# A change to a kernel

A Trainium2 kernel in Tile for eight cores. Each change is traced through the code before it is run; then its result is given, and at the end why.

## The inputs

From the reference program:

~~~python
kernel_name = 'mk_prb_d1_jaxref_r4_c800f6'
_drawn_inputs = setup_float32
def setup_float32(seed: int=0):
    np.random.seed(seed)
    _w = jnp.asarray
    def _L0_attn_setup():
        import jax, jax.numpy as jnp
        import numpy as np
        B, S, D = (2, 512, 256)
        N_HEADS, N_KV_HEADS = (16, 4)
        HEAD_DIM = D // N_HEADS
        KV_GROUPS = N_HEADS // N_KV_HEADS
        ROPE_BASE = 10000.0
        def _apply_rope(t, cos, sin):
            t1, t2 = jnp.split(t, 2, axis=-1)
            return jnp.concatenate([t1 * cos - t2 * sin, t1 * sin + t2 * cos], axis=-1)
        key = jax.random.key(0)
        ks = jax.random.split(key, 5)
        s = 0.02
        return {'x': jax.random.normal(ks[0], (B, S, D), dtype=jnp.float32), 'wq': jax.random.normal(ks[1], (D, D), dtype=jnp.float32) * s, 'wk': jax.random.normal(ks[2], (D, N_KV_HEADS * HEAD_DIM), dtype=jnp.float32) * s, 'wv': jax.random.normal(ks[3], (D, N_KV_HEADS * HEAD_DIM), dtype=jnp.float32) * s, 'wo': jax.random.normal(ks[4], (D, D), dtype=jnp.float32) * s}
    _L0_attn_in = _L0_attn_setup()
    def _L0_ffn_setup():
        import jax, jax.numpy as jnp
        import numpy as np
        B, N, D = (4, 512, 256)
        SPARSITY = 0.01
        key = jax.random.key(0)
        k1, k2, k3 = jax.random.split(key, 3)
        x = jax.random.normal(k1, (B, N, D), dtype=jnp.float32)
        spatial = jax.random.normal(k2, (D, D), dtype=jnp.float32) * 0.02
        freq = jnp.fft.fft(spatial, axis=-1)
        k = int(D * SPARSITY)
        mag = jnp.abs(freq)
        kth = jax.lax.top_k(mag, k)[0][:, -1:]
        w_sparse = jnp.where(mag >= kth, freq, 0.0 + 0j)
        bias = jax.random.normal(k3, (D,), dtype=jnp.float32) * 0.01
        return {'x': x, 'w_freq_real': jnp.real(w_sparse).astype(jnp.float32), 'w_freq_imag': jnp.imag(w_sparse).astype(jnp.float32), 'bias': bias}
    _L0_ffn_in = _L0_ffn_setup()
    _d = {'L0_attn_x': _L0_attn_in['x'], 'L0_attn_wq': _L0_attn_in['wq'], 'L0_attn_wk': _L0_attn_in['wk'], 'L0_attn_wv': _L0_attn_in['wv'], 'L0_attn_wo': _L0_attn_in['wo'], 'L0_ffn_w_freq_real': _L0_ffn_in['w_freq_real'], 'L0_ffn_w_freq_imag': _L0_ffn_in['w_freq_imag'], 'L0_ffn_bias': _L0_ffn_in['bias']}
    _x0 = _d['L0_attn_x']
    _d['L0_attn_x'] = jax.random.normal(jax.random.fold_in(jax.random.key(0), 1), (2, 2048, 256), dtype=_x0.dtype)
    del _x0
    return _d
def setup_float32(seed=0):
    import zlib
    import numpy as np
    out = dict(_drawn_inputs(seed))
    spreads = {}
    factors = {'L0_attn_wq': 8.0,
     'L0_attn_wk': 8.0,
     'L0_attn_wv': 8.0,
     'L0_attn_wo': 8.0,
     'L0_ffn_bias': 27.383}
    for name, (base, spread) in spreads.items():
        noise = np.random.default_rng([zlib.crc32(name.encode()), seed]).standard_normal(out[name].shape)
        drawn = base * np.exp(spread * noise) if base else spread * noise
        out[name] = jnp.asarray(drawn.astype(out[name].dtype))
    for name, factor in factors.items():
        out[name] = (out[name] * factor).astype(out[name].dtype)
    return out
def setup_inputs():
    return {k: jnp.asarray(v).astype(jnp.bfloat16) for k, v in setup_float32(0).items()}
~~~

## The kernel

This version passes the check below.

~~~python
import numpy as np
import ml_dtypes
from concourse import bass, mybir
F32 = mybir.dt.float32
BF = mybir.dt.bfloat16
HF = mybir.dt.float16
ACT = mybir.ActivationFunctionType
ALU = mybir.AluOpType
SHIFT = 12.0
def input_shard_spec():
    return {"L0_attn_x": ("core_a", None, None)}
def _tables():
    S = 2048
    d = np.arange(32)
    inv = 1.0 / 10000.0 ** (np.arange(8) / 8.0)
    pos = np.arange(S)
    cs = np.zeros((128, S))
    for kv in range(4):
        for dd in range(16):
            a = pos * inv[dd % 8]
            cs[kv * 32 + dd] = np.cos(a)
            cs[kv * 32 + 16 + dd] = np.sin(a) * (1.0 if dd < 8 else -1.0)
    csq = np.stack([cs[:, j::4] for j in range(4)])
    n = np.arange(256)
    ang = 2 * np.pi * np.outer(n, n) / 256.0
    dft = np.stack([np.cos(ang), np.sin(ang), -np.sin(ang)])
    p = np.arange(128)
    i = np.arange(32)
    mask = np.stack([(4 * i[None, :] + j >= p[:, None]) for j in range(4)]).astype(np.float32)
    half = np.array([0, 1, 1, 0])[(p % 32) // 8]
    dup = (
        (p[:, None] // 32 == p[None, :] // 32)
        & (p[:, None] % 8 == p[None, :] % 8)
        & (half[:, None] == half[None, :])
    ).astype(np.float32)
    ident = np.eye(128)
    sel = np.zeros((128, 4))
    for kv in range(4):
        sel[kv * 32 + 16, kv] = 1.0
    b = lambda a: np.ascontiguousarray(a.astype(ml_dtypes.bfloat16))
    h = lambda a: np.ascontiguousarray(a.astype(np.float16))
    small = np.concatenate([dup, ident, cs[:, 0:512]], axis=1)
    smallb = np.concatenate([ident, sel], axis=1)
    return h(cs), h(np.concatenate([csq, mask], axis=2)), b(dft), h(small), b(smallb)
def kernel(tc, ins, outs):
    nc = tc.nc
    out = outs[0]
    x = ins["L0_attn_x"]
    cs_np, csq_np, dft_np, small_np, smallb_np = _tables()
    cs_d = nc.inline_tensor(cs_np, name="cs_tab")
    csq_d = nc.inline_tensor(csq_np, name="csq_tab")
    dft_d = nc.inline_tensor(dft_np, name="dft_tab")
    small_d = nc.inline_tensor(small_np, name="small_tab")
    smallb_d = nc.inline_tensor(smallb_np, name="smallb_tab")
    j = nc.scalar.partition_id() % 4
    NG = 3
    groups = [list(range(8))]
    with tc.sbuf_pool(name="const", bufs=1) as cp, tc.sbuf_pool(name="work", bufs=3) as wp, tc.sbuf_pool(
        name="pt", bufs=3
    ) as pp, tc.psum_pool(name="ps", bufs=2) as ps, tc.psum_pool(name="pacc", bufs=1) as pa, tc.psum_pool(
        name="pmisc", bufs=1
    ) as pm:
        ET = mybir.EngineType
        sched = tc.manual_schedule(engines={ET.PE, ET.Activation, ET.DVE, ET.Pool, ET.SP})
        sched.__enter__()
        xt = cp.tile([128, 16, 256], BF, name="xt")
        xv = x[0].rearrange("(t p) d -> p t d", p=128)
        small = cp.tile([128, 768], HF, name="small")
        smallb = cp.tile([128, 132], BF, name="smallb")
        wq = cp.tile([128, 2, 256], BF, name="wq")
        wk = cp.tile([128, 2, 64], BF, name="wk")
        wv = cp.tile([128, 2, 64], BF, name="wv")
        cs = cp.tile([128, 1536], HF, name="cs")
        csqm = cp.tile([128, 544], HF, name="csqm")
        csq, mask = csqm[:, 0:512], csqm[:, 512:544]
        xo = cp.tile([128, 4, 256], BF, name="xo")
        bias = cp.tile([1, 256], BF, name="bias")
        ones = cp.tile([1, 128], BF, name="ones")
        dft = cp.tile([128, 3, 2, 256], BF, name="dft")
        wf = cp.tile([128, 2, 2, 256], BF, name="wf")
        vaug = cp.tile([128, 16, 4, 32], BF, name="vaug")
        woe = cp.tile([128, 4, 256], BF, name="woe")
        nsh = cp.tile([128, 1], F32, name="nsh")
        mhalf = cp.tile([128, 4], F32, name="mhalf")
        warm = cp.tile([128, 1], F32, name="warm")
        wz = cp.tile([128, 512], BF, name="wz")
        xov = x[0].rearrange("(c i j) d -> i c j d", j=4, i=128)
        def load_xo(c0, c1):
            nc.scalar.dma_start(
                out=xo[:, c0:c1],
                in_=xov[:, c0:c1, bass.ds(j, 1), :].rearrange("i c a d -> i c (a d)"),
            )
        load_xo(0, 1)
        nc.sync.dma_start(out=xt[:, 0:2, :], in_=xv[:, 0:2, :])
        nc.sync.dma_start(out=xt[:, 2:4, :], in_=xv[:, 2:4, :])
        nc.sync.dma_start(out=small[:], in_=small_d[:, :])
        nc.sync.dma_start(out=wk[:], in_=ins["L0_attn_wk"].rearrange("(k p) n -> p k n", p=128))
        nc.sync.dma_start(out=wq[:], in_=ins["L0_attn_wq"].rearrange("(k p) n -> p k n", p=128))
        nc.gpsimd.memset(nsh[:], -SHIFT)
        nc.scalar.activation(warm[:], nsh[:], ACT.Exp, scale=0.0)
        nc.scalar.dma_start(out=csqm[:], in_=csq_d[bass.ds(j, 1), :, :].rearrange("a p n -> p (a n)"))
        nc.sync.dma_start(out=wv[:], in_=ins["L0_attn_wv"].rearrange("(k p) n -> p k n", p=128))
        load_xo(1, 4)
        for c in range(1, 4):
            nc.sync.dma_start(out=xt[:, 4 * c : 4 * c + 4, :], in_=xv[:, 4 * c : 4 * c + 4, :])
        nc.sync.dma_start(out=cs[:], in_=cs_d[:, 512:2048])
        nc.sync.dma_start(out=smallb[:], in_=smallb_d[:, :])
        for a in range(3):
            nc.sync.dma_start(out=dft[:, a], in_=dft_d[a].rearrange("(k p) n -> p k n", p=128))
        nc.sync.dma_start(out=wf[:, 0], in_=ins["L0_ffn_w_freq_real"].rearrange("(k p) n -> p k n", p=128))
        nc.sync.dma_start(out=wf[:, 1], in_=ins["L0_ffn_w_freq_imag"].rearrange("(k p) n -> p k n", p=128))
        nc.sync.dma_start(out=bias[:], in_=ins["L0_ffn_bias"].rearrange("(a n) -> a n", a=1))
        nc.gpsimd.memset(wz[:], 0.0)
        nc.gpsimd.memset(mhalf[:], -0.5)
        nc.gpsimd.memset(ones[:], 1.0)
        nc.vector.memset(vaug[:, :, :, 16:32], 1.0)
        wps = ps.tile([128, NG, 512], F32, name="S")
        for i in range(10):
            nc.tensor.matmul(wps[:, 0], lhsT=wz[:, 0:128], rhs=wz[:], start=True, stop=True)
        dup = small[:, 0:128]
        ident = small[:, 128:256]
        cs0 = small[:, 256:768]
        identb = smallb[:, 0:128]
        sel = smallb[:, 128:132]
        wke = cp.tile([128, 2, 4, 2, 16], BF, name="wke")
        wqe = cp.tile([128, 2, 16, 2, 16], BF, name="wqe")
        def wdup(dst, src, n):
            for k in range(2):
                nc.scalar.copy(
                    dst[:, k],
                    src[:, k].rearrange("p (h d) -> p h d", d=16).unsqueeze(2).broadcast_to([128, n, 2, 16]),
                )
        xnT = cp.tile([128, 2, 2048], HF, name="xnT")
        xnTo = cp.tile([128, 2, 512], HF, name="xnTo")
        KT = cp.tile([128, 2048], HF, name="KT")
        QT = cp.tile([128, 4, 4, 128], HF, name="QT")
        M = cp.tile([128, 2, 256], BF, name="M")
        base = cp.tile([128, 4, 256], F32, name="base")
        mv = cp.tile([128, 20, 2], F32, name="mv")
        rstd = cp.tile([128, 20], F32, name="rstd")
        def rows(t):
            return xt[:, t, :] if t < 16 else xo[:, t - 16, :]
        def bstats(ts):
            prev = None
            for t in ts:
                st = wp.tile([128, 6], F32, name="st", bufs=8)
                nc.vector.bn_stats(st[:], rows(t))
                if prev is not None:
                    nc.vector.bn_aggr(mv[:, prev[0], :], prev[1][:])
                prev = (t, st)
            nc.vector.bn_aggr(mv[:, prev[0], :], prev[1][:])
        def rsq(t0, n):
            ve = wp.tile([128, 4], F32, name="ve", bufs=4)
            nc.vector.tensor_scalar(
                out=ve[:, 0:n], in0=mv[:, t0 : t0 + n, 1], scalar1=1e-5, scalar2=None, op0=ALU.add
            )
            nc.gpsimd.tensor_tensor(out=rstd[:, t0 : t0 + n], in0=ve[:, 0:n], in1=mhalf[:, 0:n], op=ALU.pow)
        def xnorm(t):
            xn = wp.tile([128, 256], HF, name="xn", bufs=8)
            nc.vector.tensor_scalar(
                out=xn[:],
                in0=rows(t),
                scalar1=mv[:, t, 0:1],
                scalar2=rstd[:, t : t + 1],
                op0=ALU.subtract,
                op1=ALU.mult,
            )
            return xn
        def tpose(tp, tt, xn):
            for k in range(2):
                nc.tensor.transpose(tp[:, k, tt * 128 : tt * 128 + 128], xn[:, k * 128 : k * 128 + 128], ident)
        def kmm(kp, cols):
            for k in range(2):
                nc.tensor.matmul(
                    kp, lhsT=wke[:, k].rearrange("p h r d -> p (h r d)"), rhs=xnT[:, k, cols], start=k == 0, stop=k == 1
                )
        def qmm(qp, c, gs):
            for g in gs:
                for k in range(2):
                    nc.tensor.matmul(
                        qp[:, g, :],
                        lhsT=wqe[:, k, 4 * g : 4 * g + 4].rearrange("p h r d -> p (h r d)"),
                        rhs=xnTo[:, k, 128 * c : 128 * c + 128],
                        start=k == 0,
                        stop=k == 1,
                    )
        def qrope(qp, c, g0, n):
            nc.vector.tensor_tensor(
                out=QT[:, c, g0 : g0 + n],
                in0=qp[:, g0 : g0 + n],
                in1=csq[:, 128 * c : 128 * c + 128].unsqueeze(1).broadcast_to([128, n, 128]),
                op=ALU.mult,
            )
        def p_st(ts):
            def go():
                bstats(ts)
                rsq(ts[0], len(ts))
            return go
        xns = {}
        def p_xn(ts):
            def go():
                for t in ts:
                    xns[t] = xnorm(t)
            return go
        def p_T(c):
            def go():
                tp = pm.tile([128, 2, 512], HF, name="misc")
                for tt in range(4):
                    tpose(tp, tt, xns[4 * c + tt])
                nc.vector.tensor_copy(xnT[:, :, 512 * c : 512 * c + 512], tp[:])
            return go
        def p_TO(c0, n):
            def go():
                tp = pm.tile([128, 2, 128 * n], HF, name="misc")
                for tt in range(n):
                    tpose(tp, tt, xns[16 + c0 + tt])
                nc.vector.tensor_copy(xnTo[:, :, 128 * c0 : 128 * (c0 + n)], tp[:])
            return go
        kas = {}
        def p_K(c):
            def go():
                cols = slice(512 * c, 512 * c + 512)
                kp = pm.tile([128, 512], F32, name="misc")
                kmm(kp[:], cols)
                ka = wp.tile([128, 512], HF, name="ka")
                nc.vector.tensor_tensor(out=ka[:], in0=kp[:], in1=cs[:, 512 * c - 512 : 512 * c], op=ALU.mult)
                kas[c] = ka
            return go
        def p_D(c):
            def go():
                kd = pm.tile([128, 512], F32, name="misc")
                nc.tensor.matmul(kd[:], lhsT=dup, rhs=kas[c][:], start=True, stop=True)
                nc.vector.tensor_copy(KT[:, 512 * c : 512 * c + 512], kd[:])
            return go
        def p_Q(c):
            def go():
                qp = pm.tile([128, 4, 128], F32, name="misc")
                qmm(qp, c, range(4))
                qrope(qp, c, 0, 4)
            return go
        def p_V(c):
            def go():
                vp = pm.tile([128, 4, 64], F32, name="misc")
                for tt in range(4):
                    for k in range(2):
                        nc.tensor.matmul(
                            vp[:, tt, :],
                            lhsT=xnT[:, k, 512 * c + 128 * tt : 512 * c + 128 * tt + 128],
                            rhs=wv[:, k, :],
                            start=k == 0,
                            stop=k == 1,
                        )
                nc.vector.tensor_copy(
                    vaug[:, 4 * c : 4 * c + 4, :, 0:16], vp[:].rearrange("p t (h d) -> p t h d", d=16)
                )
            return go
        tpa = pm.tile([128, 2, 256], HF, name="misc")
        S0 = ps.tile([128, NG, 512], F32, name="S")
        tpo = pa.tile([128, 2, 128], HF, name="acc")
        ka0 = wp.tile([128, 512], HF, name="ka")
        kpa, qp0, kda = S0[:, 0, 0:256], S0[:, 1].rearrange("p (g q) -> p g q", g=4), S0[:, 2, 0:256]
        bstats((0, 1))
        rsq(0, 2)
        wdup(wke, wk, 4)
        bstats((16,))
        rsq(16, 1)
        wdup(wqe, wq, 16)
        x0 = xnorm(0)
        tpose(tpa, 0, x0)
        x1 = xnorm(1)
        tpose(tpa, 1, x1)
        nc.scalar.copy(xnT[:, :, 0:256], tpa[:])
        xo0 = xnorm(16)
        tpose(tpo, 0, xo0)
        bstats((2,))
        nc.vector.tensor_copy(xnTo[:, :, 0:128], tpo[:])
        kmm(kpa, slice(0, 256))
        qmm(qp0, 0, range(0, 2))
        bstats((3,))
        rsq(2, 2)
        nc.vector.tensor_tensor(out=ka0[:, 0:256], in0=kpa, in1=cs0[:, 0:256], op=ALU.mult)
        nc.tensor.matmul(kda, lhsT=dup, rhs=ka0[:, 0:256], start=True, stop=True)
        qmm(qp0, 0, range(2, 4))
        nc.scalar.copy(KT[:, 0:256], kda)
        bstats((17,))
        rsq(17, 1)
        qrope(qp0, 0, 0, 4)
        def first_b():
            tpb = pm.tile([128, 2, 256], HF, name="misc")
            x2 = xnorm(2)
            tpose(tpb, 0, x2)
            x3 = xnorm(3)
            tpose(tpb, 1, x3)
            nc.vector.tensor_copy(xnT[:, :, 256:512], tpb[:])
            kpb = pa.tile([128, 256], F32, name="acc")
            kmm(kpb[:], slice(256, 512))
            nc.vector.tensor_tensor(out=ka0[:, 256:512], in0=kpb[:], in1=cs0[:, 256:512], op=ALU.mult)
            kdb = pm.tile([128, 256], F32, name="misc")
            nc.tensor.matmul(kdb[:], lhsT=dup, rhs=ka0[:, 256:512], start=True, stop=True)
            xns[17] = xnorm(17)
            nc.vector.tensor_copy(KT[:, 256:512], kdb[:])
        nc.gpsimd.memset(woe[:], 0.0)
        wov = ins["L0_attn_wo"].rearrange("(g k d) n -> k d g n", g=4, k=4)
        for kv in range(4):
            nc.sync.dma_start(out=woe[kv * 32 : kv * 32 + 16, :, :], in_=wov[kv])
        UT = cp.tile([128, 2, 2, 256], BF, name="UT")
        def ffn_weights():
            th = []
            for part in range(2):
                def u_part(part=part):
                    up = pm.tile([128, 2, 256], F32, name="misc")
                    for oc in range(2):
                        n = 0
                        for w_i, d_i in ((0, 0), (1, 1)) if part == 0 else ((1, 0), (0, 2)):
                            for k in range(2):
                                nc.tensor.matmul(
                                    up[:, oc],
                                    lhsT=wf[:, w_i, k, oc * 128 : oc * 128 + 128],
                                    rhs=dft[:, d_i, k, :],
                                    start=n == 0,
                                    stop=n == 3,
                                )
                                n += 1
                    nc.vector.tensor_copy(UT[:, part], up[:])
                th.append(u_part)
            def m_part():
                mp = pm.tile([128, 2, 256], F32, name="misc")
                for nk in range(2):
                    n = 0
                    for part, d_i in ((0, 0), (1, 2)):
                        for oc in range(2):
                            nc.tensor.matmul(
                                mp[:, nk],
                                lhsT=UT[:, part, oc, nk * 128 : nk * 128 + 128],
                                rhs=dft[:, d_i, oc, :],
                                start=n == 0,
                                stop=n == 3,
                            )
                            n += 1
                nc.vector.tensor_scalar(out=M[:], in0=mp[:], scalar1=1.0 / 256, scalar2=None, op0=ALU.mult)
            th.append(m_part)
            return th
        def ffn(c):
            def go():
                fp = pm.tile([128, 256], F32, name="misc")
                for k in range(2):
                    nc.tensor.matmul(
                        fp[:], lhsT=xnTo[:, k, 128 * c : 128 * c + 128], rhs=M[:, k, :], start=k == 0, stop=False
                    )
                nc.tensor.matmul(fp[:], lhsT=ones[:], rhs=bias[:], start=False, stop=True)
                nc.vector.tensor_tensor(out=base[:, c, :], in0=fp[:], in1=xo[:, c, :], op=ALU.add)
            return go
        def banks_of(c):
            full = []
            for t in range(4 * c + 1):
                for kv in range(4):
                    full.append([(t, kv, 0, 0)])
            for kv in range(4):
                full.append([(4 * c + 1, kv, 32, 0), (4 * c + 3, kv, 96, 384)])
            half = [[(4 * c + 2, kv, 64, 0)] for kv in range(4)]
            if c == 0:
                return [
                    (c, 512, [[(0, kv, 0, 0)] for kv in range(3)]),
                    (c, 384, [[(1, kv, 32, 0)] for kv in range(3)]),
                    (c, 512, [[(0, 3, 0, 0)], [(1, 3, 32, 0), (3, 3, 96, 384)]]),
                    (c, 384, [[(2, kv, 64, 0), (3, kv, 96, 256)] for kv in range(3)]),
                    (c, 256, [[(2, 3, 64, 0)]]),
                ]
            gs = [(c, 512, full[i : i + NG]) for i in range(0, len(full), NG)]
            gs += [(c, 256, half[0:2]), (c, 256, half[2:4])]
            return gs
        accs = {}
        def qk(grp):
            c, w, g = grp
            s = ps.tile([128, NG, 512], F32, name="S")
            for bi, segs in enumerate(g):
                for t, kv, off, so in segs:
                    wg = 128 - off
                    nc.tensor.matmul(
                        s[:, bi, so : so + 4 * wg],
                        lhsT=KT[kv * 32 : kv * 32 + 32, t * 128 : t * 128 + 128],
                        rhs=QT[kv * 32 : kv * 32 + 32, c, :, off:128],
                        start=True,
                        stop=True,
                    )
            return s
        def expo(grp, s):
            c, w, g = grp
            nb = len(g)
            pt = pp.tile([128, NG, 512], BF, name="P")
            nc.scalar.activation(pt[:, 0:nb, 0:w], s[:, 0:nb, 0:w], ACT.Exp, bias=nsh[:], scale=0.25)
            return pt
        def maskp(grp, pt):
            c, w, g = grp
            runs = {}
            for bi, segs in enumerate(g):
                for t, kv, off, so in segs:
                    if t >= 4 * c:
                        runs.setdefault((off, so), []).append(bi)
            for (off, so), bis in runs.items():
                wg = 128 - off
                b0, nb = bis[0], len(bis)
                v = pt[:, b0 : b0 + nb, so : so + 4 * wg].rearrange("p b (g w) -> p b g w", g=4)[:, :, :, 0:32]
                nc.vector.tensor_tensor(
                    out=v, in0=v, in1=mask.unsqueeze(1).unsqueeze(1).broadcast_to([128, nb, 4, 32]), op=ALU.mult
                )
        def pv(grp, pt):
            c, w, g = grp
            if c not in accs:
                accs[c] = pa.tile([128, 4, 128], F32, name="acc")
            acc = accs[c]
            last_t = 4 * c + 2
            for bi, segs in enumerate(g):
                for t, kv, off, so in segs:
                    wg = 128 - off
                    nc.tensor.matmul(
                        acc[kv * 32 : kv * 32 + 32, :, off:128],
                        lhsT=vaug[:, t, kv, :],
                        rhs=pt[:, bi, so : so + 4 * wg].rearrange("p (g w) -> p g w", g=4),
                        start=t == 0,
                        stop=t == last_t,
                        skip_group_check=True,
                    )
        def finish(c, q0=0, q1=128):
            st = {}
            nq = q1 - q0
            def f1():
                o = wp.tile([128, 4, nq], BF, name="o")
                nc.vector.tensor_copy(o[:], accs[c][:, :, q0:q1])
                st["o"] = o
            def f2():
                o = st["o"]
                lp = pm.tile([128, 4, 4], F32, name="misc")
                for g in range(4):
                    nc.tensor.matmul(lp[0:nq, g, :], lhsT=o[:, g, :], rhs=sel, start=True, stop=True)
                rb = wp.tile([128, 4, 4], F32, name="rb")
                nc.vector.reciprocal(rb[0:nq], lp[0:nq])
                rc = wp.tile([128, 4, 4, 32], BF, name="rc")
                nc.vector.tensor_copy(rc[0:nq], rb[0:nq].unsqueeze(3).broadcast_to([nq, 4, 4, 32]))
                st["rc"] = rc
            def f3():
                o = st["o"]
                bp = pm.tile([128, 4, nq], F32, name="misc")
                for g in range(4):
                    nc.tensor.matmul(
                        bp[:, g, :],
                        lhsT=st["rc"][0:nq, g].rearrange("p k d -> p (k d)"),
                        rhs=identb[0:nq, 0:nq],
                        start=True,
                        stop=True,
                    )
                on = wp.tile([128, 4, nq], BF, name="on")
                nc.vector.tensor_tensor(out=on[:], in0=o[:], in1=bp[:], op=ALU.mult)
                st["on"] = on
            def f4():
                op = pm.tile([128, 256], F32, name="misc")
                for g in range(4):
                    nc.tensor.matmul(op[q0:q1], lhsT=st["on"][:, g, :], rhs=woe[:, g, :], start=g == 0, stop=g == 3)
                res = wp.tile([128, 256], BF, name="res", bufs=5)
                nc.vector.tensor_tensor(out=res[q0:q1], in0=op[q0:q1], in1=base[q0:q1, c, :], op=ALU.add)
                every = cp.tile([128, 8, 256], BF, name=f"every{c}_{q0}")
                with tc.collective(replica_groups=groups, shared_outs=[every[q0:q1]], sems=1) as cc:
                    (recv,) = cc.sems
                    inc = cc.remote_dma_broadcast_einops(
                        every[q0:q1], res[q0:q1], remote_sem=recv, repeat="R p f -> S p R f"
                    )
                    cc.wait_inc(recv, inc, acquire=[every[q0:q1]])
                for b in range(2):
                    nc.sync.dma_start(
                        out=out[b, 512 * c + 4 * q0 : 512 * c + 4 * q1, :].rearrange("(i j) d -> i j d", j=4),
                        in_=every[q0:q1, 4 * b : 4 * b + 4, :],
                    )
            return [f1, f2, f3, f4]
        allg = [banks_of(c) for c in range(4)]
        flat = [g for c in range(4) for g in allg[c]]
        fins = [finish(c) for c in range(3)]
        fA, fB = finish(3, 0, 64), finish(3, 64, 128)
        fw = ffn_weights()
        N = len(flat)
        pre = {
            0: [first_b],
            1: [p_V(0), p_TO(1, 1)],
            2: [p_Q(1)],
            6: [p_T(1)],
            7: [p_K(1)],
            8: [p_D(1)],
            9: [p_V(1)],
            10: [p_TO(2, 2)],
            11: [p_Q(2)],
            12: [p_Q(3)],
            15: [p_T(2)],
            16: [p_K(2)],
            17: [p_D(2)],
            18: [p_V(2)],
            19: [fw[0]],
            20: [fw[1]],
            21: [fw[2]],
            22: [ffn(0)],
            23: [fins[0][1]],
            24: [fins[0][2]],
            25: [fins[0][3]],
            26: [ffn(1)],
            27: [fins[1][1]],
            28: [fins[1][2]],
            29: [fins[1][3]],
            31: [p_T(3)],
            32: [p_K(3)],
            33: [p_D(3)],
            34: [p_V(3)],
            35: [ffn(2)],
            36: [fins[2][1]],
            37: [fins[2][2]],
            38: [fins[2][3]],
            39: [ffn(3)],
            N - 1: [fA[1]],
        }
        post = {
            2: [p_st((4, 5))],
            3: [p_st((6, 7))],
            4: [p_xn((4, 5))],
            5: [p_xn((6, 7))],
            7: [p_st((18, 19))],
            9: [p_xn((18, 19))],
            11: [p_st((8, 9))],
            12: [p_st((10, 11))],
            13: [p_xn((8, 9))],
            14: [p_xn((10, 11))],
            19: [p_st((12, 13))],
            21: [p_st((14, 15))],
            23: [p_xn((12, 13))],
            25: [p_xn((14, 15))],
            N - 2: [fA[0]],
        }
        S = {0: qk(flat[0])}
        P = {}
        for n in range(N):
            c = flat[n][0]
            P[n] = expo(flat[n], S.pop(n))
            if n + 1 < N:
                S[n + 1] = qk(flat[n + 1])
            if n > 0:
                maskp(flat[n - 1], P[n - 1])
            for th in pre.get(n, ()):
                th()
            if n > 0:
                pv(flat[n - 1], P.pop(n - 1))
                if flat[n - 1][0] != c:
                    fins[flat[n - 1][0]][0]()
            for th in post.get(n, ()):
                th()
        maskp(flat[N - 1], P[N - 1])
        fA[2]()
        pv(flat[N - 1], P.pop(N - 1))
        fB[0]()
        fB[1]()
        fA[3]()
        fB[2]()
        fB[3]()
        sched.__exit__(None, None, None)
~~~

## The check

Each version is built for the chip and then run in the instruction-level simulator with its race detector on. The run must end, and the outputs must be finite and agree with the reference within bounds. A version can fail by a data race, a semaphore race, a deadlock, NaN or inf, wrong values, a read of memory that it has not written, or a refusal by the build. The simulator fills memory that was never written with NaN and refuses most reads of bytes that still belong to an earlier tile. Tile gives a tile its slot at its first write; tiles of one tag take their slots in the order in which the code first writes them, while other ready work may be reordered; a deadlock over slots is found when the kernel is built. The race detector takes semaphore waits and drains, with what follows from them, as order. Queue order serves between TensorE's matmuls and transposes, except in the row-tile case below; on another engine it does not order a compute instruction's write after an earlier compute instruction's read, whatever the distance. It also counts as data races, when nothing orders them, two engines on one PSUM bank and 32-partition quadrant, reads included; two matmuls from different row tiles of one tiling mode into one bank and quadrant; and two Pool instructions in which different Q7 cores both read or both write the same 16 partitions, the cores being counted from each operand's start partition. A wait on an engine's compute instruction covers its earlier compute instructions. Most reads of SBUF or PSUM bytes last written under another tensor's name are refused, padding included.

## Change 1, to the kernel above

~~~diff
--- before.py
+++ after.py
@@ -93,9 +93,9 @@
         load_xo(0, 1)
         nc.sync.dma_start(out=xt[:, 0:2, :], in_=xv[:, 0:2, :])
         nc.sync.dma_start(out=xt[:, 2:4, :], in_=xv[:, 2:4, :])
+        nc.sync.dma_start(out=wq[:], in_=ins["L0_attn_wq"].rearrange("(k p) n -> p k n", p=128))
+        nc.sync.dma_start(out=wk[:], in_=ins["L0_attn_wk"].rearrange("(k p) n -> p k n", p=128))
         nc.sync.dma_start(out=small[:], in_=small_d[:, :])
-        nc.sync.dma_start(out=wk[:], in_=ins["L0_attn_wk"].rearrange("(k p) n -> p k n", p=128))
-        nc.sync.dma_start(out=wq[:], in_=ins["L0_attn_wq"].rearrange("(k p) n -> p k n", p=128))
         nc.gpsimd.memset(nsh[:], -SHIFT)
         nc.scalar.activation(warm[:], nsh[:], ACT.Exp, scale=0.0)
         nc.scalar.dma_start(out=csqm[:], in_=csq_d[bass.ds(j, 1), :, :].rearrange("a p n -> p (a n)"))
@@ -238,33 +238,36 @@
                 qmm(qp, c, range(4))
                 qrope(qp, c, 0, 4)
             return go
-        def p_V(c):
-            def go():
-                vp = pm.tile([128, 4, 64], F32, name="misc")
-                for tt in range(4):
-                    for k in range(2):
-                        nc.tensor.matmul(
-                            vp[:, tt, :],
-                            lhsT=xnT[:, k, 512 * c + 128 * tt : 512 * c + 128 * tt + 128],
-                            rhs=wv[:, k, :],
-                            start=k == 0,
-                            stop=k == 1,
-                        )
+        def vmm(c):
+            vp = pm.tile([128, 4, 64], F32, name="misc")
+            for tt in range(4):
+                for k in range(2):
+                    nc.tensor.matmul(
+                        vp[:, tt, :],
+                        lhsT=xnT[:, k, 512 * c + 128 * tt : 512 * c + 128 * tt + 128],
+                        rhs=wv[:, k, :],
+                        start=k == 0,
+                        stop=k == 1,
+                    )
+            def done():
                 nc.vector.tensor_copy(
                     vaug[:, 4 * c : 4 * c + 4, :, 0:16], vp[:].rearrange("p t (h d) -> p t h d", d=16)
                 )
-            return go
+            return vp, done
+        def p_V(c):
+            return lambda: vmm(c)[1]()
         tpa = pm.tile([128, 2, 256], HF, name="misc")
         S0 = ps.tile([128, NG, 512], F32, name="S")
         tpo = pa.tile([128, 2, 128], HF, name="acc")
         ka0 = wp.tile([128, 512], HF, name="ka")
         kpa, qp0, kda = S0[:, 0, 0:256], S0[:, 1].rearrange("p (g q) -> p g q", g=4), S0[:, 2, 0:256]
+        wdup(wqe, wq, 16)
+        wdup(wke, wk, 4)
         bstats((0, 1))
         rsq(0, 2)
-        wdup(wke, wk, 4)
+        bstats((2,))
         bstats((16,))
         rsq(16, 1)
-        wdup(wqe, wq, 16)
         x0 = xnorm(0)
         tpose(tpa, 0, x0)
         x1 = xnorm(1)
@@ -272,18 +275,14 @@
         nc.scalar.copy(xnT[:, :, 0:256], tpa[:])
         xo0 = xnorm(16)
         tpose(tpo, 0, xo0)
-        bstats((2,))
+        bstats((3,))
         nc.vector.tensor_copy(xnTo[:, :, 0:128], tpo[:])
         kmm(kpa, slice(0, 256))
-        qmm(qp0, 0, range(0, 2))
-        bstats((3,))
+        qmm(qp0, 0, range(4))
         rsq(2, 2)
         nc.vector.tensor_tensor(out=ka0[:, 0:256], in0=kpa, in1=cs0[:, 0:256], op=ALU.mult)
         nc.tensor.matmul(kda, lhsT=dup, rhs=ka0[:, 0:256], start=True, stop=True)
-        qmm(qp0, 0, range(2, 4))
         nc.scalar.copy(KT[:, 0:256], kda)
-        bstats((17,))
-        rsq(17, 1)
         qrope(qp0, 0, 0, 4)
         def first_b():
             tpb = pm.tile([128, 2, 256], HF, name="misc")
@@ -291,14 +290,19 @@
             tpose(tpb, 0, x2)
             x3 = xnorm(3)
             tpose(tpb, 1, x3)
+            bstats((17,))
+            rsq(17, 1)
             nc.vector.tensor_copy(xnT[:, :, 256:512], tpb[:])
             kpb = pa.tile([128, 256], F32, name="acc")
             kmm(kpb[:], slice(256, 512))
+            vp, vdone = vmm(0)
+            xns[17] = xnorm(17)
             nc.vector.tensor_tensor(out=ka0[:, 256:512], in0=kpb[:], in1=cs0[:, 256:512], op=ALU.mult)
-            kdb = pm.tile([128, 256], F32, name="misc")
+            kdb = pa.tile([128, 256], F32, name="acc")
             nc.tensor.matmul(kdb[:], lhsT=dup, rhs=ka0[:, 256:512], start=True, stop=True)
-            xns[17] = xnorm(17)
+            maskp(flat[0], P[0])
             nc.vector.tensor_copy(KT[:, 256:512], kdb[:])
+            vdone()
         nc.gpsimd.memset(woe[:], 0.0)
         wov = ins["L0_attn_wo"].rearrange("(g k d) n -> k d g n", g=4, k=4)
         for kv in range(4):
@@ -479,56 +483,55 @@
         N = len(flat)
         pre = {
             0: [first_b],
-            1: [p_V(0), p_TO(1, 1)],
-            2: [p_Q(1)],
-            6: [p_T(1)],
-            7: [p_K(1)],
-            8: [p_D(1)],
-            9: [p_V(1)],
-            10: [p_TO(2, 2)],
-            11: [p_Q(2)],
-            12: [p_Q(3)],
-            15: [p_T(2)],
-            16: [p_K(2)],
-            17: [p_D(2)],
-            18: [p_V(2)],
-            19: [fw[0]],
-            20: [fw[1]],
-            21: [fw[2]],
-            22: [ffn(0)],
-            23: [fins[0][1]],
-            24: [fins[0][2]],
-            25: [fins[0][3]],
-            26: [ffn(1)],
-            27: [fins[1][1]],
-            28: [fins[1][2]],
-            29: [fins[1][3]],
-            31: [p_T(3)],
-            32: [p_K(3)],
-            33: [p_D(3)],
-            34: [p_V(3)],
-            35: [ffn(2)],
-            36: [fins[2][1]],
-            37: [fins[2][2]],
-            38: [fins[2][3]],
-            39: [ffn(3)],
+            1: [p_TO(1, 1), p_Q(1)],
+            7: [p_T(1)],
+            8: [p_K(1)],
+            9: [p_D(1)],
+            10: [p_V(1)],
+            11: [p_TO(2, 1)],
+            12: [p_Q(2)],
+            18: [p_T(2)],
+            19: [p_K(2)],
+            20: [p_D(2)],
+            21: [p_V(2)],
+            22: [fw[0]],
+            23: [fw[1], p_TO(3, 1)],
+            24: [fw[2]],
+            25: [p_Q(3)],
+            26: [ffn(0)],
+            27: [fins[0][1]],
+            28: [fins[0][2]],
+            31: [fins[0][3]],
+            32: [ffn(1)],
+            33: [p_T(3)],
+            34: [p_K(3)],
+            35: [p_D(3)],
+            36: [p_V(3)],
+            37: [fins[1][1]],
+            38: [fins[1][2]],
+            39: [fins[1][3]],
+            40: [ffn(2)],
+            41: [fins[2][1]],
+            42: [fins[2][2]],
+            43: [fins[2][3]],
+            44: [ffn(3)],
             N - 1: [fA[1]],
         }
         post = {
-            2: [p_st((4, 5))],
-            3: [p_st((6, 7))],
-            4: [p_xn((4, 5))],
-            5: [p_xn((6, 7))],
-            7: [p_st((18, 19))],
-            9: [p_xn((18, 19))],
-            11: [p_st((8, 9))],
-            12: [p_st((10, 11))],
-            13: [p_xn((8, 9))],
-            14: [p_xn((10, 11))],
-            19: [p_st((12, 13))],
-            21: [p_st((14, 15))],
-            23: [p_xn((12, 13))],
-            25: [p_xn((14, 15))],
+            4: [p_st((4, 5))],
+            5: [p_st((6, 7)), p_xn((4, 5))],
+            6: [p_xn((6, 7))],
+            9: [p_st((18,))],
+            10: [p_xn((18,))],
+            15: [p_st((8, 9))],
+            16: [p_st((10, 11)), p_xn((8, 9))],
+            17: [p_xn((10, 11))],
+            21: [p_st((19,))],
+            22: [p_xn((19,))],
+            24: [p_st((12, 13))],
+            26: [p_st((14, 15))],
+            31: [p_xn((12, 13))],
+            32: [p_xn((14, 15))],
             N - 2: [fA[0]],
         }
         S = {0: qk(flat[0])}
@@ -538,7 +541,7 @@
             P[n] = expo(flat[n], S.pop(n))
             if n + 1 < N:
                 S[n + 1] = qk(flat[n + 1])
-            if n > 0:
+            if n > 1:
                 maskp(flat[n - 1], P[n - 1])
             for th in pre.get(n, ()):
                 th()
~~~

### Trace

1. The hunks in order, without judgement.
 - Load hunk: the `wq`, `wk` and `small` loads on the sync queue are reordered, with the same tiles and shapes.
 - `p_V` becomes `vmm(c)`, which returns `vp` (tag `misc`, one slot) and `done`, the copy into `vaug`.
 - The opening: `wdup(wqe)` and `wdup(wke)` go first on ScalarE, `bstats((2,))` and `bstats((3,))` move earlier, `qmm(qp0, 0, range(4))` is one call, and tile 17's statistics leave the opening.
 - `first_b`: gains statistics for 17, `vmm(0)`, `maskp(flat[0], P[0])` and `vdone()`; `kdb` moves from `misc` to `acc`.
 - `pre` and `post`: new trip numbers for almost every thunk, and `p_TO(2, 2)` becomes two calls with n = 1.
 - Main loop: `if n > 0` before `maskp` becomes `if n > 1`.

2. Loads. Can a consumer meet an unwritten `wq` or `wk`? Both DMAs are still issued before `wdup`, and Tile places the waits from the traced writes. The readers `src[:, k]` follow in program order. `small` is read first by `tpose` through `ident`, after its load. This closes.

3. Opening statistics. `bstats((0, 1))` writes `mv[:, 0:2]`, and `rsq(0, 2)` reads them. `bstats((2,))` and `bstats((3,))` both come before `rsq(2, 2)`, which writes `rstd[:, 2:4]`. `bstats((16,))` comes before `rsq(16, 1)`. In `first_b`, `xnorm(17)` now follows `bstats((17,))` and `rsq(17, 1)`. Every `rstd` column has its writer before its reader.

4. PSUM in the opening. `S0` holds `kpa` in bank 0 of its slot, `qp0` in bank 1 and `kda` in bank 2. The four `qmm` groups write bank 1 while VectorE reads bank 0 for `ka0`: different banks. `qrope` reads bank 1 after all the matmuls. Each `qmm` group finishes its k = 0, 1 pair before the next one starts in that bank, so clearing the written bits under a `start` loses no open sum. This closes.

5. `first_b` slots. The order on `misc` is `tpa`, `tpb`, `vp`, then the `tp` of `p_TO(1, 1)`. The first write of `vp` comes after the copy out of `tpb` in program order, and `vdone()` reads `vp` before the next `misc` write. The order on `acc` is `tpo`, `kpb`, `kdb`, `accs[0]`. The first write of `kdb` needs `kpb` released, and its last reader is the `ka0[:, 256:512]` multiply, traced just before. `kdb` is read by the `KT[:, 256:512]` copy before `pv(flat[0])` at n = 1. Is there a cycle over slots? No tile waits for a later one of its own tag, so none is seen.

6. Data of `vmm(0)`. It reads `xnT[:, k, 0:512]`, whose halves are written by the ScalarE copy of `tpa` and the VectorE copy of `tpb`, both earlier. Bank sharing: `vp` is in the `misc` bank, while `kpb` and `kdb` are in the `acc` bank, so the VectorE read of `kpb` does not meet `vmm` writes. `vdone()` fills `vaug[:, 0:4, :, 0:16]` before any `pv`.

7. The mask guard. At n = 0, `P[0] = expo(...)` and `flat` exist before `first_b` runs, so `maskp(flat[0], P[0])` is defined. At n = 1 the guard skips it; n = 2 masks `flat[1]`, n = 51 masks `flat[50]`, and the tail masks `flat[51]`. Each group is masked once, before its `pv`. This closes.

8. Group numbering, needed for the tables. c = 0 gives 5 groups, flat 0 to 4. c = 1 has 5·4 + 4 = 24 full banks, so 8 groups plus 2: flat 5 to 14. c = 2 has 36 + 4 = 40, so 14 + 2: flat 15 to 30. c = 3 has 52 + 4 = 56, so 19 + 2: flat 31 to 51. N = 52, and the greatest ordinary key, 44, is below N − 2 = 50.

9. Query side. The order in trip n is `expo(n)`, `qk(flat[n + 1])`, `maskp`, `pre[n]`, `pv(flat[n - 1])`, `post[n]`. QT chunk 1 is written at pre 1 and first read by `qk(flat[5])` at n = 4. Chunk 2 is written at pre 12, first read at n = 14. Chunk 3 is written at pre 25, first read at n = 30. `xns[18]` comes at post 10 for `p_TO(2, 1)` at pre 11; `xns[19]` at post 22 for `p_TO(3, 1)` at pre 23. All are in time.

10. Key side, chunk 1. `p_T(1)` is at pre 7, with `xns[4..7]` from posts 5 and 6. `p_K(1)` is at pre 8, and `p_D(1)`, the only writer of `KT[:, 512:1024]`, is at pre 9. Who reads that range first? For c = 1, entries 0 to 15 of `full` are t = 0 to 3, and entries 16 to 19 are t = 4. Groups of three: flat 5 = 0:3, flat 6 = 3:6, flat 7 = 6:9, flat 8 = 9:12, flat 9 = 12:15, flat 10 = 15:18. Flat 10 therefore holds (3, 3), (4, 0) and (4, 1).

11. When is flat 10 issued? In trip n = 9, by `S[n + 1] = qk(flat[n + 1])`. Its second matmul has `lhsT=KT[kv * 32 : kv * 32 + 32, t * 128 : t * 128 + 128]` = `KT[0:32, 512:640]`, and its third reads `KT[32:64, 512:640]`. `pre[9]`, holding `p_D(1)`, comes further down in the same trip. Before the change `p_D(1)` was at pre 8, before `qk(flat[10])`: exactly in time, with no spare trip. Now the write is traced after the read.

12. Could the scheduler or a dependency turn this round? Tile's tracking makes dependencies from the traced order, so the `KT[:, 512:1024]` copy becomes a write after the read, held until those matmuls finish. The earlier writes of `KT` cover only columns 0:256 and 256:512. `KT` is one tile of `cp` under its own name, with no memset. The read therefore meets columns 512:640 never written, which the simulator fills with NaN. If carried on, the NaN scores would go through `ACT.Exp` into `P[10]` and into `acc`.

13. Key and value side, other chunks. Chunk 2: t = 8 entries start at 32, in group 10, flat 25, issued at n = 24; `p_D(2)` is at pre 20. Chunk 3: t = 12 entries start at 48, in group 16, flat 47, issued at n = 46; `p_D(3)` is at pre 35. `p_V(1)` at pre 10 comes before `pv(flat[10])` at n = 11, the first to read `vaug` tile 4. `p_V(2)` at 21 and `p_V(3)` at 36 are early enough. Only chunk 1 is late.

14. Remaining thunks. `fw[2]` writes `M` at pre 24, before `ffn(0)` at 26. `ffn(1)` at 32 precedes the `fins[1][3]` read of `base` at 39, `ffn(2)` at 40 precedes 43, and `ffn(3)` at 44 precedes the tail. Inside the loop the `o` tiles come at n = 5, 15, 31 and 50; the fourth reuses the slot last read at pre 28. The eight `xn` slots are consumed by transposes before reuse. No second fault shows.

15. Weighing. The `KT` read at n = 9 is certain on every schedule, because the only writer of those bytes is later in program order. Nothing earlier was found to fail. The forecast is a failure by reading never-written memory; the less likely label for the same event is the NaN that it carries onward.

Verdict before the run: it reads memory that it has not written, or goes out of bounds (chance of passing: 3 in 100).

### Result

The version read memory that it had not written, or went out of bounds.

~~~text
concourse.bass_interp.WorkerFailure: Worker process crashed during simulation: 1 (exit code 1), 2 (exit code 1), 3 (exit code 1), 4 (exit code 1), 5 (exit code 1), 6 (exit code 1), 7 (exit code 1), 8 (exit code 1)
Worker 1 raised RuntimeError: Attempt to read data for sbuf tensor KT_176 (id: 29) accessed memory that's uninitialized
(The other workers' errors are in this exception's `raised`, and on stderr.)
~~~

## Trying a fix

Steps 10 to 12 found it. The message's `KT_176` (id 29), reported by worker 1, is `KT`; `qk(flat[10])` in trip 9 reads its columns 512:640 before `p_D(1)` in `pre[9]` writes them. The change's line `9: [p_D(1)]` is one trip late. `p_D(1)` must run by `pre[8]`, after `p_K(1)`.

~~~diff
--- before.py
+++ after.py
@@ -486,6 +486,5 @@
             1: [p_TO(1, 1), p_Q(1)],
             7: [p_T(1)],
-            8: [p_K(1)],
-            9: [p_D(1)],
+            8: [p_K(1), p_D(1)],
             10: [p_V(1)],
             11: [p_TO(2, 1)],
~~~

Trip 8 now writes `KT[:, 512:1024]` before trip 9 issues `qk(flat[10])`; `p_T(1)` still follows `xns[6]` and `xns[7]`. The new risk is `kp` and `kd` sharing the one `misc` slot in a trip. The multiply into `kas[1]` frees `kp` before the `kd` matmul, so no cycle arises. Chunks 2 and 3 keep their spare trips, and the tile sizes stay as they are. A hidden fault in `first_b` is unlikely, since its work was traced before trip 9. Chance of passing: 94 in 100.

The patched version passed the check.

The run confirms that the write of key chunk 1 now comes before its first read; it was not run on a chip. This cures the fault and adds no order beyond need. It gives up the trip that the change, like the kernel before it, left between `p_K(1)` and `p_D(1)`, so no group's scores stand between them any more: in the change those of group 10 did, and in the kernel before it those of group 9. Chunks 2 and 3 need no mending. The pass does not prove each hunk alone.

## Why change 1 failed

The rule is that a read takes the writes traced before it. A later write is only ordered behind the read, so it can never supply the bytes. `qk` runs one group ahead and stands above `pre[n]`, so a thunk in `pre[n]` serves `qk(flat[n + 2])` at the earliest. Before the change, the key write stood exactly that far ahead.

A chip would be harmed too. By the code, nothing puts those key columns there before the matmuls, so the scores of part of chunk 1 would come from whatever bytes SBUF held (not run).

The trace in hindsight. The forecast was right. Steps 10 and 11 decided it, and both hold. The recount gives 5, 10, 16 and 21 groups, N = 52, and first reads of new key chunks at n = 9, 24 and 46. The patched version keeps the new `first_b`, the `if n > 1` guard and the key and value trips of chunks 2 and 3, so its pass supports the closings of steps 5, 6, 7 and 13. The trace named no second fault, and the run showed none.

To carry over. When thunks are moved to new trips of a software-pipelined loop, work out for each chunk the first group that reads it and the trip that issues that group. Here `qk` runs one group ahead and before `pre[n]`, so the writer must stand in an earlier trip.
